# A change to a kernel

A Trainium2 kernel in raw Bass. Each change is traced through the code before it is run; then its result is given, and at the end why.

## The inputs

From the reference program:

~~~python
kernel_name = 'mk_dlrm_tower_d1_rec_r8_fc60b7'
~~~

The reference program's inputs, by name, type and shape:

~~~text
dense_ctx: float32 [512, 16]
ids: int32 [512, 39]
tbl_0: float32 [1250, 16]
tbl_1: float32 [1000, 16]
tbl_2: float32 [1250, 16]
tbl_3: float32 [125000, 16]
tbl_4: float32 [1250, 16]
tbl_5: float32 [1000, 16]
tbl_6: float32 [12500, 16]
tbl_7: float32 [1000, 16]
tbl_8: float32 [12500, 16]
tbl_9: float32 [1000, 16]
tbl_10: float32 [1250, 16]
tbl_11: float32 [1250, 16]
tbl_12: float32 [1000, 16]
tbl_13: float32 [1000, 16]
tbl_14: float32 [125000, 16]
tbl_15: float32 [1250, 16]
tbl_16: float32 [1250, 16]
tbl_17: float32 [1000, 16]
tbl_18: float32 [1250, 16]
tbl_19: float32 [1250, 16]
tbl_20: float32 [1000, 16]
tbl_21: float32 [1250, 16]
tbl_22: float32 [12500, 16]
tbl_23: float32 [125000, 16]
tbl_24: float32 [125000, 16]
tbl_25: float32 [1250, 16]
tbl_26: float32 [1000, 16]
tbl_27: float32 [1000, 16]
tbl_28: float32 [125000, 16]
tbl_29: float32 [125000, 16]
tbl_30: float32 [1000, 16]
tbl_31: float32 [12500, 16]
tbl_32: float32 [125000, 16]
tbl_33: float32 [12500, 16]
tbl_34: float32 [1250, 16]
tbl_35: float32 [1000, 16]
tbl_36: float32 [12500, 16]
tbl_37: float32 [125000, 16]
tbl_38: float32 [12500, 16]
W_top1: float32 [272, 512]
b_top1: float32 [512]
W_top2: float32 [512, 256]
b_top2: float32 [256]
W_top3: float32 [256, 1]
L0_rec_W0: float32 [1521, 128]
L0_rec_W1: float32 [2496, 128]
L0_rec_W2: float32 [2496, 128]
L0_rec_b0: float32 [128]
L0_rec_b1: float32 [128]
L0_rec_b2: float32 [128]
~~~

## The kernel

This version passes the check below.

~~~python
from contextlib import ExitStack
from itertools import cycle
import concourse.bass as bass
import concourse.mybir as mybir
F32 = mybir.dt.float32
F32R = mybir.dt.float32r
I32 = mybir.dt.int32
ALU = mybir.AluOpType
ACT = mybir.ActivationFunctionType
AX_X = mybir.AxisListType.X
P = 128
F = 39
D = 16
B = 512
CB = 32
CN = CB * D
CHUNKS = B // CB
PAIRS = CHUNKS // 2
HALF = 64
L = 128
OFFS = 20
J0 = 3
R0 = J0 * F
T0 = -(-OFFS // J0)
R0_LAST = (OFFS - J0 * (T0 - 1)) * F
T1 = -(-F // 2)
G = 4
H = 2
NG1 = -(-T1 // G)
K0 = -(-T0 // H)
XROWS = 59
NG = 10
GF = P // CB
DOUBLE = 2
C_RING = 4
HL_RING = 2
BY_POOL = 1
TOP = 512
TOP2 = 256
DENSE = 16
def build(nc, table, ids, bases, w0a, w0b, w1s, w1f, w2s, w2f, biases, denseT, wt1, bt1, wt2, bt2, wt3, out):
    ctx = ExitStack()
    with ctx:
        def sb(name, shape, dt=F32):
            return ctx.enter_context(nc.sbuf_tensor(name, shape, dt))
        def bank(name):
            return ctx.enter_context(nc.psum_tensor(name, [P, CN], F32))
        def sem(name):
            return ctx.enter_context(nc.semaphore(name))
        xT = [nc.dram_tensor(f"xT{q}", [XROWS, CN], F32, kind="Internal") for q in range(2)]
        ids_sb = sb("ids_sb", [P, CHUNKS * NG], I32)
        bases_sb = sb("bases_sb", [P, NG], I32)
        rows_sb = sb("rows_sb", [P, 2, NG], I32)
        emb = sb("emb", [P, 2, NG, D])
        xa = sb("xa", [R0, CN])
        xb = sb("xb", [R0, T0, CN])
        xrep = sb("xrep", [P, NG1 + DOUBLE, G, CN])
        zf = sb("zf", [P, C_RING, H, CN])
        hl = sb("hl", [P, HL_RING, 2, H, CN], F32R)
        z0 = sb("z0", [R0, 2, H, CN])
        hl0 = sb("hl0", [R0, K0, 2, H, CN], F32R)
        zb = sb("zb", [P, H, CN])
        hlb = sb("hlb", [P, 2, H, CN], F32R)
        w0_sb = sb("w0_sb", [R0, 2, T0, L], F32R)
        w1_sb = sb("w1_sb", [P, 2, NG1, H, L], F32R)
        w2_sb = sb("w2_sb", [P, 2, NG1, H, L], F32R)
        w1f_sb = sb("w1f_sb", [P, NG1, H, L])
        w2f_sb = sb("w2f_sb", [P, NG1, H, L])
        bias_sb = sb("bias_sb", [P, 3])
        direct01 = sb("direct01", [P, 2, CN])
        direct2 = sb("direct2", [P, CN])
        sums01 = sb("sums01", [P, B])
        sums2 = sb("sums2", [P, B])
        wt3_sb = sb("wt3_sb", [P, TOP2 // P])
        bt1_sb = sb("bt1_sb", [P, TOP // P])
        bt2_sb = sb("bt2_sb", [P, TOP2 // P])
        zf_flat = zf[:].rearrange("p r h n -> p (r h n)")
        NW = NG1 * H * L
        w1_in_sb = zf_flat[:, 0:NW]
        w2_in_sb = zf_flat[:, NW:2 * NW]
        w0f = zf_flat[0:R0, 2 * NW:2 * NW + T0 * L]
        w0_in1 = z0[:, 1].rearrange("p h n -> p (h n)")[:, 0:T0 * L]
        w0f_tiles = w0f.rearrange("p (t l) -> p t l", l=L)
        z_first = [z0[:, 0], z0[:, 1], zb[0:R0], zf[0:R0, 0]]
        xr = [xrep[:, n].rearrange("p g n -> p (g n)") for n in range(DOUBLE)]
        wt1_sb = xr[0][:, 0:2 * TOP].rearrange("p (k m) -> p k m", m=TOP)
        wt2_sb = xr[0][:, 2 * TOP:2 * TOP + TOP // P * TOP2].rearrange("p (k m) -> p k m", m=TOP2)
        wt1d_sb = xr[1][0:DENSE, 0:TOP]
        dense_sb = xr[1][0:DENSE, TOP:TOP + B]
        top1 = zf_flat[:, 0:TOP // P * B].rearrange("p (m b) -> p m b", b=B)
        top2 = zf_flat[:, TOP // P * B:(TOP + TOP2) // P * B].rearrange("p (m b) -> p m b", b=B)
        y_sb = zf_flat[0:1, (TOP + TOP2) // P * B:((TOP + TOP2) // P + 1) * B]
        w_whole = [w0f, w1_in_sb, w2_in_sb]
        w_parts = [[w0_sb[:, s].rearrange("p t l -> p (t l)") for s in range(2)]]
        w_parts += [[w[:, s].rearrange("p g h l -> p (g h l)") for s in range(2)] for w in (w1_sb, w2_sb)]
        acc = [bank("acc0"), bank("acc1")]
        h1 = bank("h1")
        h2 = bank("h2")
        zs = ctx.enter_context(nc.psum_tensor("zs", [P, 2, H, CN], F32))
        ids_in = sem("ids_in")
        small_in = sem("small_in")
        w0_in = sem("w0_in")
        w12_in = sem("w12_in")
        top_in = sem("top_in")
        top_small_in = sem("top_small_in")
        w_step = sem("w_step")
        w_hi = sem("w_hi")
        rows_ready = sem("rows_ready")
        gathers_begun = sem("gathers_begun")
        copies_begun = sem("copies_begun")
        gathered = [sem(f"gathered{q}") for q in range(2)]
        xT_written = [sem(f"xT_written{q}") for q in range(2)]
        x0_loaded = sem("x0_loaded")
        xrep_loaded = [sem(f"xrep_loaded{g}") for g in range(NG1 + DOUBLE)]
        zf_made = sem("zf_made")
        zf_free = sem("zf_free")
        zs_made = sem("zs_made")
        hi_made = sem("hi_made")
        lo_made = sem("lo_made")
        hl_free = sem("hl_free")
        z0_made = sem("z0_made")
        hi0_made = sem("hi0_made")
        lo0_made = sem("lo0_made")
        hl0_free = sem("hl0_free")
        zb_made = sem("zb_made")
        hib_made = sem("hib_made")
        lob_made = sem("lob_made")
        hlb_free = sem("hlb_free")
        h1_ready = sem("h1_ready")
        h2_ready = sem("h2_ready")
        direct01_ready = sem("direct01_ready")
        direct2_ready = sem("direct2_ready")
        sums01_done = sem("sums01_done")
        sums2_done = sem("sums2_done")
        top_done = sem("top_done")
        top_relu = sem("top_relu")
        y_done = sem("y_done")
        y_out = sem("y_out")
        block = ctx.enter_context(nc.Block())
        def group(layer, c, g):
            return c * (2 * NG1) + ((layer - 1) * NG1 + g)
        def split_group(layer, c, g):
            return c * (2 * (NG1 - 1)) + ((layer - 1) * (NG1 - 1) + g - (1 if g > BY_POOL else 0))
        def pool_group(layer, c):
            return c * 2 + (layer - 1)
        def over_pairs(eng, pair):
            pair(0, True, False)
            with eng.Fori(1, PAIRS - 1) as i:
                pair(i, False, False)
            pair(PAIRS - 1, False, True)
        def known(c, *values):
            return isinstance(c, int) and c in values
        def xrep_slot(q, g):
            return q * DOUBLE + g if g < DOUBLE else g + DOUBLE
        def tiles0(k):
            return min(H, T0 - H * k)
        def product0(eng, k, dst):
            n = tiles0(k)
            eng.tensor_tensor(dst[:, 0:n, :], xb[:, H * k:H * k + n, :],
                              xa[:].unsqueeze(1).to_broadcast([R0, n, CN]), ALU.mult).then_inc(z0_made, 1)
        def rest0(eng, c, k):
            n = tiles0(k)
            eng.wait_ge(hi0_made, (c - 1) * K0 + (k + 1))
            eng.tensor_tensor(hl0[:, k, 1, 0:n, :], z0[:, k % 2, 0:n, :], hl0[:, k, 0, 0:n, :].bitcast(F32),
                              ALU.subtract).then_inc(lo0_made, 1)
        @block.sync
        def _(sp):
            sp.dma_start(ids_sb[:], ids).then_inc(ids_in, 16)
            sp.dma_start(bases_sb[:], bases).then_inc(ids_in, 16)
            sp.dma_start(bias_sb[:], biases).then_inc(small_in, 16)
            sp.dma_start(w0f, w0a.rearrange("p t l -> p (t l)")).then_inc(w0_in, 16)
            sp.dma_start(w0_in1, w0b.rearrange("p t l -> p (t l)")).then_inc(w0_in, 16)
            sp.dma_start(w1_in_sb, w1s).then_inc(w12_in, 16)
            sp.dma_start(w2_in_sb, w2s).then_inc(w12_in, 16)
            sp.dma_start(w1f_sb[:].rearrange("p g h l -> p (g h l)"), w1f).then_inc(w12_in, 16)
            sp.dma_start(w2f_sb[:].rearrange("p g h l -> p (g h l)"), w2f).then_inc(w12_in, 16)
            sp.dma_start(wt3_sb[:], wt3).then_inc(top_small_in, 16)
            sp.dma_start(bt1_sb[:], bt1).then_inc(top_small_in, 16)
            sp.dma_start(bt2_sb[:], bt2).then_inc(top_small_in, 16)
            def transpose_x(i, q):
                sp.wait_ge(gathered[q], (i + 1) * (NG * 16))
                sp.sem_inc(copies_begun, 1)
                if not known(i, 0):
                    sp.wait_ge(x0_loaded, (i * 2 + q - 1) * (2 * J0 * 16))
                    sp.sem_inc(copies_begun, 1)
                    for g in range(NG1):
                        sp.wait_ge(xrep_loaded[xrep_slot(q, g)], (i if g < DOUBLE else i * 2 + q - 1) * 32)
                        sp.sem_inc(copies_begun, 1)
                for row0, n0, n1, parts in ((0, 0, NG - 1, P), (0, NG - 1, NG, (F - GF * (NG - 1)) * CB),
                                            (F, 0, (XROWS - F) // GF, P)):
                    dst = bass.AP(tensor=xT[q], offset=(row0 + GF * n0) * CN,
                                  ap=[[D, parts], [GF * CN, n1 - n0], [1, D]])
                    sp.dma_start(dst, emb[0:parts, q, n0:n1, :]).then_inc(xT_written[q], 16)
                sp.wait_ge(xT_written[q], (i + 1) * (3 * 16))
                sp.sem_inc(copies_begun, 1)
            def load_x0(i, q):
                c = i * 2 + q
                if not known(c, 0):
                    sp.wait_ge(z0_made, c * K0)
                for j in range(J0):
                    rows = slice(j * F, (j + 1) * F)
                    sp.dma_start(xa[rows, :], xT[q].ap()[0:F, :]).then_inc(x0_loaded, 16)
                    window = bass.AP(tensor=xT[q], offset=j * CN, ap=[[CN, F], [J0 * CN, T0], [1, CN]])
                    sp.dma_start(xb[rows, :, :], window).then_inc(x0_loaded, 16)
            def load_xrep(i, q, groups):
                c = i * 2 + q
                for g in groups:
                    back = 2 if g < DOUBLE else 1
                    if not (isinstance(c, int) and c < back):
                        if g == BY_POOL:
                            sp.wait_ge(zb_made, pool_group(2, c - back) + 1)
                        else:
                            sp.wait_ge(zs_made, split_group(2, c - back, g) + 1)
                    for a in range(2):
                        src = bass.AP(tensor=xT[q], offset=(2 * G * g + a) * CN,
                                      ap=[[0, HALF], [2 * CN, G], [1, CN]])
                        slot = xrep_slot(q, g)
                        sp.dma_start(xrep[a * HALF:(a + 1) * HALF, slot, :, :], src).then_inc(xrep_loaded[slot], 16)
            early, late = range(DOUBLE), range(DOUBLE, NG1)
            transpose_x(0, 0)
            load_x0(0, 0)
            load_xrep(0, 0, range(0, 2))
            transpose_x(0, 1)
            load_xrep(0, 0, range(2, 3))
            load_x0(0, 1)
            load_xrep(0, 0, range(3, NG1))
            def pair(i, first, last):
                for q in range(2):
                    if last and q == 1:
                        break
                    i1, q1 = (i, 1) if q == 0 else (i + 1, 0)
                    load_xrep(i1, q1, early)
                    if not last:
                        transpose_x(i + 1, q)
                        load_x0(i + 1, q)
                    load_xrep(i1, q1, late)
            over_pairs(sp, pair)
            sp.wait_ge(zb_made, pool_group(2, CHUNKS - 2) + 1)
            sp.wait_ge(zs_made, split_group(2, CHUNKS - 2, 0) + 1)
            sp.dma_start(dense_sb, denseT).then_inc(top_in, 16)
            sp.dma_start(wt1_sb[0:HALF, 0, :], wt1[HALF:P, :]).then_inc(top_in, 16)
            sp.dma_start(wt1_sb[HALF:P, 0, :], wt1[0:HALF, :]).then_inc(top_in, 16)
            sp.dma_start(wt1_sb[:, 1, :], wt1[P:2 * P, :]).then_inc(top_in, 16)
            sp.dma_start(wt1d_sb, wt1[2 * P:, :]).then_inc(top_in, 16)
            sp.dma_start(wt2_sb, wt2.rearrange("(k p) n -> p k n", p=P)).then_inc(top_in, 16)
            sp.wait_ge(y_done, 1)
            sp.dma_start(out.rearrange("b o -> o b"), y_sb).then_inc(y_out, 16)
            sp.wait_ge(y_out, 16)
        @block.gpsimd
        def _(pool):
            def begin_gather(i, q):
                if not known(i, 0):
                    pool.wait_ge(xT_written[q], i * (3 * 16))
                pool.tensor_tensor(rows_sb[:, q, :], ids_sb[:, bass.ds((i * 2 + q) * NG, NG)],
                                   bases_sb[:], ALU.add).then_inc(rows_ready, 1)
                pool.wait_ge(rows_ready, i * 2 + (q + 1))
                pool.sem_inc(gathers_begun, 1)
            def gather(q, gathers):
                for g in gathers:
                    n = min(P, (F - GF * g) * CB)
                    pool.indirect_dma_start(
                        out=emb[0:n, q, g, :], out_offset=None, in_=table,
                        in_offset=bass.IndirectOffsetOnAxis(ap=rows_sb[0:n, q, g:g + 1], axis=0),
                    ).then_inc(gathered[q], 16)
            def product(c, k):
                if k == 0:
                    pool.wait_ge(x0_loaded, (c + 1) * (2 * J0 * 16))
                if not (known(c, 1) and k < 2):
                    pool.wait_ge(lo0_made, (c - 1) * K0 + (k - 1))
                product0(pool, k, z0[:, k % 2])
            def rest_b(layer, c):
                pool.wait_ge(hib_made, pool_group(layer, c) + 1)
                pool.tensor_tensor(hlb[:, 1], zb[:], hlb[:, 0].bitcast(F32), ALU.subtract).then_inc(lob_made, 1)
            pool.wait_ge(ids_in, 32)
            for c in range(3):
                begin_gather(c // 2, c % 2)
                gather(c % 2, range(NG))
            pool.wait_ge(hl0_free, K0)
            def pair(i, first, last):
                for q in range(2):
                    c = i * 2 + q
                    more0 = not (last and q == 1)
                    start = first and q == 0
                    gathers = not known(c, *range(CHUNKS - 3, CHUNKS))
                    if start:
                        product(1, 0)
                        product(1, 1)
                        rest_b(1, 0)
                        rest0(pool, 1, 0)
                        product(1, 2)
                    if more0:
                        rest0(pool, c + 1, 1)
                        product(c + 1, 3)
                    if gathers:
                        begin_gather(i + 1 + q, 1 - q)
                    if more0:
                        rest0(pool, c + 1, 2)
                    if gathers:
                        gather(1 - q, range(0, 1))
                    if not start:
                        rest_b(1, c)
                    if gathers:
                        gather(1 - q, range(1, 2))
                    if more0:
                        rest0(pool, c + 1, 3)
                    if gathers:
                        gather(1 - q, range(2, 6))
                    if not last:
                        product(c + 2, 0)
                    if gathers:
                        gather(1 - q, range(6, NG))
                    rest_b(2, c)
                    if not last:
                        product(c + 2, 1)
                        rest0(pool, c + 2, 0)
                        product(c + 2, 2)
            pair(0, True, False)
            with pool.Fori(1, PAIRS - 2) as i:
                pair(i, False, False)
            pair(PAIRS - 2, False, False)
            pair(PAIRS - 1, False, True)
        @block.vector
        def _(dve):
            h_of = {1: h1, 2: h2}
            def products(dst, layer, c, q, g, half, made):
                in0 = xrep[:, xrep_slot(q, g), half * H:(half + 1) * H, :]
                dve.tensor_tensor(dst, in0, h_of[layer][:].unsqueeze(1).to_broadcast([P, H, CN]),
                                  ALU.mult).then_inc(made, 1)
            def group_products(layer, c, q, g):
                dve.wait_ge(zf_free, group(layer, c, g) + 1)
                products(zf[:, next(zf_slots)], layer, c, q, g, 1, zf_made)
                if g == BY_POOL:
                    if not (known(c, 0) and layer == 1):
                        dve.wait_ge(lob_made, pool_group(layer, c))
                    products(zb[:], layer, c, q, g, 0, zb_made)
                    return
                at = split_group(layer, c, g)
                if not (isinstance(at, int) and at < 2):
                    dve.wait_ge(lo_made, at - 1)
                products(zs[:, made[0] % 2], layer, c, q, g, 0, zs_made)
                made[0] += 1
            def group_rest(layer, c, g, back):
                n = made[0] - 1 - back
                dve.wait_ge(hi_made, split_group(layer, c, g) + 1)
                dve.tensor_tensor(hl[:, n % HL_RING, 1], zs[:, n % 2], hl[:, n % HL_RING, 0].bitcast(F32),
                                  ALU.subtract).then_inc(lo_made, 1)
            def stage(layer, c, q, loaded=None):
                waiting = None
                for g in range(NG1):
                    if loaded is not None:
                        dve.wait_ge(*loaded(g))
                    group_products(layer, c, q, g)
                    if waiting is not None:
                        group_rest(layer, c, waiting, 0 if g == BY_POOL else 1)
                        waiting = None
                    if g != BY_POOL:
                        waiting = g
                group_rest(layer, c, waiting, 0)
            def sum_over_d(sums, direct, c, done):
                dve.tensor_reduce(sums[:, bass.ds(c * CB, CB)],
                                  direct.rearrange("p (b d) -> p b d", d=D), AX_X,
                                  ALU.add).then_inc(done, 1)
            def layer2_sums(c):
                dve.wait_ge(direct2_ready, c + 1)
                sum_over_d(sums2, direct2[:], c, sums2_done)
            def layer01_sums(c, q):
                dve.wait_ge(direct01_ready, (c + 1) * 2)
                sum_over_d(sums01, direct01[:, q], c, sums01_done)
            dve.wait_ge(w0_in, 32)
            dve.tensor_tensor(w0f, w0f, w0_in1, ALU.add).then_inc(w_step, 1)
            dve.wait_ge(w_hi, 3)
            for w, src in zip(w_parts, w_whole):
                dve.tensor_tensor(w[1], src, w[0].bitcast(F32), ALU.subtract).then_inc(w_step, 1)
            dve.wait_ge(x0_loaded, 2 * J0 * 16)
            dve.wait_ge(w_step, 4)
            for k in range(K0):
                product0(dve, k, z_first[k])
            zf_slots = cycle(range(C_RING))
            made = [0]
            def pair(i, first, last):
                for q in range(2):
                    c = i * 2 + q
                    dve.wait_ge(h1_ready, (c + 1) * 2)
                    stage(1, c, q, lambda g: (xrep_loaded[xrep_slot(q, g)],
                                              (i + 1 if g < DOUBLE else c + 1) * 32))
                    if not (first and q == 0):
                        layer2_sums(c - 1)
                        layer01_sums(c - 1, 1 - q)
                    dve.wait_ge(h2_ready, (c + 1) * 2)
                    stage(2, c, q)
            over_pairs(dve, pair)
            layer01_sums(CHUNKS - 1, 1)
            layer2_sums(CHUNKS - 1)
        @block.tensor
        def _(pe):
            pe.sem_inc(zf_free, C_RING)
            pe.sem_inc(hl_free, HL_RING)
            banks = cycle(acc)
            zf_slots = cycle(range(C_RING))
            used = [0]
            def first_layer0():
                bank = next(banks)
                for k in range(K0):
                    pe.wait_ge(z0_made, k + 1)
                    for u in range(tiles0(k)):
                        t = H * k + u
                        rows = R0_LAST if t == T0 - 1 else R0
                        mm = pe.matmul(bank[:], w0f_tiles[0:rows, t, :], z_first[k][0:rows, u, :],
                                       start=(t == 0), stop=(t == T0 - 1))
                    mm.then_inc(hl0_free, 1)
            def layer0(c, bank_read):
                bank = next(banks)
                pe.wait_ge(*bank_read)
                for k in range(K0):
                    n = tiles0(k)
                    pe.wait_ge(hi0_made, (c - 1) * K0 + (k + 1))
                    for part_w, part_z in ((1, 0), (0, 0), (0, 1)):
                        if part_z:
                            pe.wait_ge(lo0_made, (c - 1) * K0 + (k + 1))
                        for u in range(n):
                            t = H * k + u
                            rows = R0_LAST if t == T0 - 1 else R0
                            mm = pe.matmul(bank[:], w0_sb[0:rows, part_w, t, :], hl0[0:rows, k, part_z, u, :],
                                           start=(t == 0 and part_w == 1),
                                           stop=(t == T0 - 1 and part_z == 1))
                    mm.then_inc(hl0_free, 1)
            def layer12(layer, c, bank_read):
                w, wf = ((w1_sb, w1f_sb), (w2_sb, w2f_sb))[layer - 1]
                bank = next(banks)
                pe.wait_ge(*bank_read)
                def split_pass(g, parts, part_w, part_z, stop=False):
                    for u in range(H):
                        mm = pe.matmul(bank[:], w[:, part_w, g, u, :], parts[:, part_z, u, :],
                                       start=False, stop=(stop and u == H - 1))
                    return mm
                def rest_pass(g, back, stop=False):
                    pe.wait_ge(lo_made, split_group(layer, c, g) + 1)
                    split_pass(g, hl[:, (used[0] - 1 - back) % HL_RING], 0, 1, stop).then_inc(hl_free, 1)
                waiting = None
                for g in range(NG1):
                    if g == NG1 - 1:
                        pe.wait_ge(lob_made, pool_group(layer, c) + 1)
                        split_pass(BY_POOL, hlb, 1, 0)
                        split_pass(BY_POOL, hlb, 0, 0)
                        split_pass(BY_POOL, hlb, 0, 1).then_inc(hlb_free, 1)
                    pe.wait_ge(zf_made, group(layer, c, g) + 1)
                    slot = next(zf_slots)
                    for u in range(H):
                        rows = HALF if g == NG1 - 1 and u == H - 1 else P
                        mm = pe.matmul(bank[:], wf[0:rows, g, u, :], zf[0:rows, slot, u, :],
                                       start=(g == 0 and u == 0), stop=False)
                    mm.then_inc(zf_free, 1)
                    if g != BY_POOL:
                        pe.wait_ge(hi_made, split_group(layer, c, g) + 1)
                        parts = hl[:, used[0] % HL_RING]
                        used[0] += 1
                        split_pass(g, parts, 1, 0)
                        split_pass(g, parts, 0, 0)
                    if waiting is not None:
                        rest_pass(waiting, 0 if g == BY_POOL else 1)
                        waiting = None
                    if g != BY_POOL:
                        waiting = g
                rest_pass(waiting, 0, stop=True)
            pe.wait_ge(w_step, 4)
            first_layer0()
            def pair(i, first, last):
                for q in range(2):
                    c = i * 2 + q
                    end = last and q == 1
                    layer12(1, c, (w12_in, 64) if first and q == 0 else (direct01_ready, c * 2 + 1))
                    if not end:
                        layer0(c + 1, (direct01_ready, 1) if first and q == 0 else (direct2_ready, c))
                    layer12(2, c, (direct2_ready, c) if end else (direct01_ready, c * 2 + 2))
            over_pairs(pe, pair)
            pe.wait_ge(top_small_in, 3 * 16)
            pe.wait_ge(top_in, 6 * 16)
            pe.wait_ge(sums01_done, CHUNKS)
            pe.wait_ge(sums2_done, CHUNKS)
            for m in range(TOP // P):
                cols = slice(m * P, (m + 1) * P)
                pe.matmul(zs[:, m // 2, m % 2, :], wt1_sb[:, 0, cols], sums01[:], start=True, stop=False)
                pe.matmul(zs[:, m // 2, m % 2, :], wt1_sb[:, 1, cols], sums2[:], start=False, stop=False)
                pe.matmul(zs[:, m // 2, m % 2, :], wt1d_sb[:, cols], dense_sb, start=False,
                          stop=True).then_inc(top_done, 1)
            pe.wait_ge(direct2_ready, CHUNKS)
            for k in range(TOP // P):
                pe.wait_ge(top_relu, k + 1)
                for m in range(TOP2 // P):
                    mm = pe.matmul(acc[m][:], wt2_sb[:, k, m * P:(m + 1) * P], top1[:, k, :],
                                   start=(k == 0), stop=(k == TOP // P - 1))
                    if k == TOP // P - 1:
                        mm.then_inc(top_done, 1)
            for k in range(TOP2 // P):
                pe.wait_ge(top_relu, TOP // P + k + 1)
                mm = pe.matmul(zs[0:1, 0, 0, :], wt3_sb[:, k:k + 1], top2[:, k, :],
                               start=(k == 0), stop=(k == TOP2 // P - 1))
            mm.then_inc(top_done, 1)
        @block.scalar
        def _(act):
            lo, hi = slice(0, HALF), slice(HALF, P)
            banks = cycle(acc)
            made = [0]
            def relu(dst, src, rows, layer):
                return act.activation(dst, src, ACT.Relu, bias=bias_sb[rows, layer:layer + 1])
            def split0(c, k):
                n = tiles0(k)
                act.wait_ge(hl0_free, (c - 1) * K0 + (k + 1))
                act.wait_ge(z0_made, c * K0 + (k + 1))
                act.copy(hl0[:, k, 0, 0:n, :], z0[:, k % 2, 0:n, :]).then_inc(hi0_made, 1)
            def split12(layer, c, g):
                if g == BY_POOL:
                    if not (known(c, 0) and layer == 1):
                        act.wait_ge(hlb_free, pool_group(layer, c))
                    act.wait_ge(zb_made, pool_group(layer, c) + 1)
                    act.copy(hlb[:, 0], zb[:]).then_inc(hib_made, 1)
                    return
                at = split_group(layer, c, g)
                act.wait_ge(hl_free, at + 1)
                act.wait_ge(zs_made, at + 1)
                act.copy(hl[:, made[0] % HL_RING, 0], zs[:, made[0] % 2]).then_inc(hi_made, 1)
                made[0] += 1
            def layer0(c, q):
                bank = next(banks)
                act.wait_ge(hl0_free, (c + 1) * K0)
                if not known(c, 0):
                    act.wait_ge(zs_made, split_group(1, c - 1, NG1))
                relu(h1[lo, :], bank[lo, :], lo, 0).then_inc(h1_ready, 1)
                relu(h1[hi, :], bank[lo, :], lo, 0).then_inc(h1_ready, 1)
                if not known(c, 0, 1):
                    act.wait_ge(sums01_done, c - 1)
                relu(direct01[hi, q, :], bank[hi, :], hi, 0).then_inc(direct01_ready, 1)
            def layer1(c, q):
                bank = next(banks)
                act.wait_ge(hl_free, split_group(1, c, NG1) + HL_RING)
                if not known(c, 0):
                    act.wait_ge(zs_made, split_group(2, c - 1, NG1))
                relu(h2[lo, :], bank[lo, :], lo, 1).then_inc(h2_ready, 1)
                relu(h2[hi, :], bank[lo, :], lo, 1).then_inc(h2_ready, 1)
                relu(direct01[lo, q, :], bank[hi, :], hi, 1).then_inc(direct01_ready, 1)
            def layer2(c, bank):
                act.wait_ge(hl_free, split_group(2, c, NG1) + HL_RING)
                if not known(c, 0):
                    act.wait_ge(sums2_done, c)
                relu(direct2[:], bank[:], slice(0, P), 2).then_inc(direct2_ready, 1)
            act.wait_ge(small_in, 16)
            act.wait_ge(w12_in, 64)
            act.wait_ge(w_step, 1)
            for w, src in zip(w_parts, w_whole):
                act.copy(w[0], src).then_inc(w_hi, 1)
            layer0(0, 0)
            layer2_bank = [None]
            def pair(i, first, last):
                for q in range(2):
                    c = i * 2 + q
                    start = first and q == 0
                    for g in range(NG1):
                        split12(1, c, g)
                        if start and g:
                            split0(1, g - 1)
                        if g in (0, 2) and not start and not (last and q == 1):
                            split0(c + 1, 2 + g // 2)
                        if g == 2 and not start:
                            layer2(c - 1, layer2_bank[0])
                    layer1(c, q)
                    for g in range(NG1):
                        split12(2, c, g)
                        if g == 2 and not (last and q == 1):
                            layer0(c + 1, 1 - q)
                        if g in (2, 4) and not last:
                            split0(c + 2, g // 2 - 1)
                    layer2_bank[0] = next(banks)
            over_pairs(act, pair)
            layer2(CHUNKS - 1, layer2_bank[0])
            act.wait_ge(top_small_in, 3 * 16)
            for m in range(TOP // P):
                act.wait_ge(top_done, m + 1)
                act.activation(top1[:, m, :], zs[:, m // 2, m % 2, :], ACT.Relu,
                               bias=bt1_sb[:, m:m + 1]).then_inc(top_relu, 1)
            for m in range(TOP2 // P):
                act.wait_ge(top_done, TOP // P + m + 1)
                act.activation(top2[:, m, :], acc[m][:], ACT.Relu,
                               bias=bt2_sb[:, m:m + 1]).then_inc(top_relu, 1)
            act.wait_ge(top_done, TOP // P + TOP2 // P + 1)
            act.copy(y_sb, zs[0:1, 0, 0, :]).then_inc(y_done, 1)
def kernel(**inputs):
    import numpy as np
    import concourse.bacc as bacc
    from concourse.bass_utils import run_bass_kernel_spmd
    a = {n: np.asarray(v) for n, v in inputs.items()}
    tables = [a[f"tbl_{f}"] for f in range(F)]
    first_row = np.cumsum([0] + [t.shape[0] for t in tables[:-1]])
    ids = np.zeros((B, NG * GF), np.int32)
    ids[:, :F] = a["ids"]
    ids = ids.reshape(CHUNKS, CB, NG, GF).transpose(3, 1, 0, 2).reshape(P, CHUNKS * NG)
    bases = np.zeros(NG * GF, np.int32)
    bases[:F] = first_row
    bases = np.repeat(bases.reshape(NG, GF).T, CB, axis=0)
    w0 = a["L0_rec_W0"].reshape(F, F, L)
    w0a = np.zeros((J0, F, T0, L), w0.dtype)
    w0b = np.zeros((J0, F, T0, L), w0.dtype)
    f = np.arange(F)
    for k in range(OFFS):
        t, j = divmod(k, J0)
        w0a[j, :, t] = w0[f, (f + k) % F]
        if k:
            w0b[j, :, t] = w0[(f + k) % F, f]
    w12 = []
    for name in ("L0_rec_W1", "L0_rec_W2"):
        w = np.zeros((NG1 * G * P, L), a[name].dtype)
        w[:F * HALF] = a[name]
        w = w.reshape(NG1, 2, H, P, L).transpose(1, 3, 0, 2, 4).reshape(2, P, NG1 * H * L)
        w12.append((w[0], w[1]))
    arrays = {
        "table": np.concatenate(tables, axis=0),
        "ids": ids,
        "bases": bases,
        "w0a": w0a.reshape(R0, T0, L),
        "w0b": w0b.reshape(R0, T0, L),
        "w1s": w12[0][0],
        "w1f": w12[0][1],
        "w2s": w12[1][0],
        "w2f": w12[1][1],
        "biases": np.stack([a["L0_rec_b0"], a["L0_rec_b1"], a["L0_rec_b2"]], axis=1),
        "denseT": a["dense_ctx"].T,
        "wt1": a["W_top1"],
        "bt1": a["b_top1"].reshape(TOP // P, P).T,
        "wt2": a["W_top2"],
        "bt2": a["b_top2"].reshape(TOP2 // P, P).T,
        "wt3": a["W_top3"].reshape(TOP2 // P, P).T,
    }
    arrays = {n: np.ascontiguousarray(v) for n, v in arrays.items()}
    nc = bacc.Bacc("TRN2", target_bir_lowering=False, num_devices=1)
    args = {n: nc.dram_tensor(n, v.shape, mybir.dt.from_np(v.dtype), kind="ExternalInput").ap()
            for n, v in arrays.items()}
    y = nc.dram_tensor("y", (B, 1), F32, kind="ExternalOutput").ap()
    build(nc, out=y, **args)
    r = run_bass_kernel_spmd(nc, [arrays], core_ids=[0])
    return r.results[0]["y"]
~~~

## The check

Each version is built for the chip and then run in the instruction-level simulator with its race detector on. The run must end, and the outputs must be finite and agree with the reference within bounds. A version can fail by a data race, a semaphore race, a deadlock, NaN or inf, wrong values, a read of memory that it has not written, or a refusal by the build. The simulator fills memory that was never written with NaN and refuses most reads of bytes that still belong to an earlier tile. The race detector takes semaphore waits and drains, with what follows from them, as order. Queue order serves between TensorE's matmuls and transposes, except in the row-tile case below; on another engine it does not order a compute instruction's write after an earlier compute instruction's read, whatever the distance. It also counts as data races, when nothing orders them, two engines on one PSUM bank and 32-partition quadrant, reads included; two matmuls from different row tiles of one tiling mode into one bank and quadrant; and two Pool instructions in which different Q7 cores both read or both write the same 16 partitions, the cores being counted from each operand's start partition. A wait on an engine's compute instruction covers its earlier compute instructions. Most reads of SBUF or PSUM bytes last written under another tensor's name are refused, padding included.

## Change 1, to the kernel above

~~~diff
--- before.py
+++ after.py
@@ -34,7 +34,9 @@
 DOUBLE = 2
 C_RING = 4
 HL_RING = 2
-BY_POOL = 1
+BY_POOL = {1: (1,), 2: (1, 3)}
+POOLS = sum(len(g) for g in BY_POOL.values())
+SPLITS = 2 * NG1 - POOLS
 TOP = 512
 TOP2 = 256
 DENSE = 16
@@ -118,6 +120,7 @@
         hi_made = sem("hi_made")
         lo_made = sem("lo_made")
         hl_free = sem("hl_free")
+        z00_made = sem("z00_made")
         z0_made = sem("z0_made")
         hi0_made = sem("hi0_made")
         lo0_made = sem("lo0_made")
@@ -139,10 +142,12 @@
         block = ctx.enter_context(nc.Block())
         def group(layer, c, g):
             return c * (2 * NG1) + ((layer - 1) * NG1 + g)
+        def pools_before(layer, g):
+            return (len(BY_POOL[1]) if layer == 2 else 0) + sum(1 for b in BY_POOL[layer] if b < g)
         def split_group(layer, c, g):
-            return c * (2 * (NG1 - 1)) + ((layer - 1) * (NG1 - 1) + g - (1 if g > BY_POOL else 0))
-        def pool_group(layer, c):
-            return c * 2 + (layer - 1)
+            return c * SPLITS + ((layer - 1) * NG1 + g - pools_before(layer, g))
+        def pool_group(layer, c, g):
+            return c * POOLS + pools_before(layer, g)
         def over_pairs(eng, pair):
             pair(0, True, False)
             with eng.Fori(1, PAIRS - 1) as i:
@@ -156,8 +161,9 @@
             return min(H, T0 - H * k)
         def product0(eng, k, dst):
             n = tiles0(k)
+            made = z0_made if k else z00_made
             eng.tensor_tensor(dst[:, 0:n, :], xb[:, H * k:H * k + n, :],
-                              xa[:].unsqueeze(1).to_broadcast([R0, n, CN]), ALU.mult).then_inc(z0_made, 1)
+                              xa[:].unsqueeze(1).to_broadcast([R0, n, CN]), ALU.mult).then_inc(made, 1)
         def rest0(eng, c, k):
             n = tiles0(k)
             eng.wait_ge(hi0_made, (c - 1) * K0 + (k + 1))
@@ -196,7 +202,9 @@
             def load_x0(i, q):
                 c = i * 2 + q
                 if not known(c, 0):
-                    sp.wait_ge(z0_made, c * K0)
+                    sp.wait_ge(z00_made, c)
+                    sp.sem_inc(copies_begun, 1)
+                    sp.wait_ge(z0_made, c * (K0 - 1))
                 for j in range(J0):
                     rows = slice(j * F, (j + 1) * F)
                     sp.dma_start(xa[rows, :], xT[q].ap()[0:F, :]).then_inc(x0_loaded, 16)
@@ -207,8 +215,10 @@
                 for g in groups:
                     back = 2 if g < DOUBLE else 1
                     if not (isinstance(c, int) and c < back):
-                        if g == BY_POOL:
-                            sp.wait_ge(zb_made, pool_group(2, c - back) + 1)
+                        if g in BY_POOL[2]:
+                            sp.wait_ge(zb_made, pool_group(2, c - back, g) + 1)
+                        elif g == NG1 - 1:
+                            sp.wait_ge(zf_made, group(2, c - back, g) + 1)
                         else:
                             sp.wait_ge(zs_made, split_group(2, c - back, g) + 1)
                     for a in range(2):
@@ -235,7 +245,7 @@
                         load_x0(i + 1, q)
                     load_xrep(i1, q1, late)
             over_pairs(sp, pair)
-            sp.wait_ge(zb_made, pool_group(2, CHUNKS - 2) + 1)
+            sp.wait_ge(zb_made, pool_group(2, CHUNKS - 2, 1) + 1)
             sp.wait_ge(zs_made, split_group(2, CHUNKS - 2, 0) + 1)
             sp.dma_start(dense_sb, denseT).then_inc(top_in, 16)
             sp.dma_start(wt1_sb[0:HALF, 0, :], wt1[HALF:P, :]).then_inc(top_in, 16)
@@ -268,8 +278,8 @@
                 if not (known(c, 1) and k < 2):
                     pool.wait_ge(lo0_made, (c - 1) * K0 + (k - 1))
                 product0(pool, k, z0[:, k % 2])
-            def rest_b(layer, c):
-                pool.wait_ge(hib_made, pool_group(layer, c) + 1)
+            def rest_b(layer, c, g):
+                pool.wait_ge(hib_made, pool_group(layer, c, g) + 1)
                 pool.tensor_tensor(hlb[:, 1], zb[:], hlb[:, 0].bitcast(F32), ALU.subtract).then_inc(lob_made, 1)
             pool.wait_ge(ids_in, 32)
             for c in range(3):
@@ -279,41 +289,38 @@
             def pair(i, first, last):
                 for q in range(2):
                     c = i * 2 + q
-                    more0 = not (last and q == 1)
                     start = first and q == 0
                     gathers = not known(c, *range(CHUNKS - 3, CHUNKS))
                     if start:
                         product(1, 0)
                         product(1, 1)
-                        rest_b(1, 0)
+                        rest_b(1, 0, 1)
                         rest0(pool, 1, 0)
                         product(1, 2)
-                    if more0:
-                        rest0(pool, c + 1, 1)
-                        product(c + 1, 3)
+                        rest0(pool, 1, 1)
+                        product(1, 3)
+                        rest0(pool, 1, 2)
+                        rest0(pool, 1, 3)
+                        product(2, 0)
                     if gathers:
                         begin_gather(i + 1 + q, 1 - q)
-                    if more0:
-                        rest0(pool, c + 1, 2)
+                        gather(1 - q, range(0, 3))
+                    if not start:
+                        rest_b(1, c, 1)
                     if gathers:
-                        gather(1 - q, range(0, 1))
-                    if not start:
-                        rest_b(1, c)
-                    if gathers:
-                        gather(1 - q, range(1, 2))
-                    if more0:
-                        rest0(pool, c + 1, 3)
-                    if gathers:
-                        gather(1 - q, range(2, 6))
-                    if not last:
-                        product(c + 2, 0)
-                    if gathers:
-                        gather(1 - q, range(6, NG))
-                    rest_b(2, c)
+                        gather(1 - q, range(3, NG))
                     if not last:
                         product(c + 2, 1)
                         rest0(pool, c + 2, 0)
+                    rest_b(2, c, 1)
+                    if not last:
                         product(c + 2, 2)
+                        rest0(pool, c + 2, 1)
+                    rest_b(2, c, 3)
+                    if not last:
+                        product(c + 2, 3)
+                        rest0(pool, c + 2, 2)
+                        rest0(pool, c + 2, 3)
             pair(0, True, False)
             with pool.Fori(1, PAIRS - 2) as i:
                 pair(i, False, False)
@@ -326,16 +333,18 @@
                 in0 = xrep[:, xrep_slot(q, g), half * H:(half + 1) * H, :]
                 dve.tensor_tensor(dst, in0, h_of[layer][:].unsqueeze(1).to_broadcast([P, H, CN]),
                                   ALU.mult).then_inc(made, 1)
-            def group_products(layer, c, q, g):
+            def float_products(layer, c, q, g):
                 dve.wait_ge(zf_free, group(layer, c, g) + 1)
                 products(zf[:, next(zf_slots)], layer, c, q, g, 1, zf_made)
-                if g == BY_POOL:
-                    if not (known(c, 0) and layer == 1):
-                        dve.wait_ge(lob_made, pool_group(layer, c))
+            def split_products(layer, c, q, g):
+                if g in BY_POOL[layer]:
+                    at = pool_group(layer, c, g)
+                    if not known(at, 0):
+                        dve.wait_ge(lob_made, at)
                     products(zb[:], layer, c, q, g, 0, zb_made)
                     return
                 at = split_group(layer, c, g)
-                if not (isinstance(at, int) and at < 2):
+                if not known(at, 0, 1):
                     dve.wait_ge(lo_made, at - 1)
                 products(zs[:, made[0] % 2], layer, c, q, g, 0, zs_made)
                 made[0] += 1
@@ -349,11 +358,16 @@
                 for g in range(NG1):
                     if loaded is not None:
                         dve.wait_ge(*loaded(g))
-                    group_products(layer, c, q, g)
+                    if layer == 2 and g == NG1 - 1:
+                        split_products(layer, c, q, g)
+                        float_products(layer, c, q, g)
+                    else:
+                        float_products(layer, c, q, g)
+                        split_products(layer, c, q, g)
                     if waiting is not None:
-                        group_rest(layer, c, waiting, 0 if g == BY_POOL else 1)
+                        group_rest(layer, c, waiting, 0 if g in BY_POOL[layer] else 1)
                         waiting = None
-                    if g != BY_POOL:
+                    if g not in BY_POOL[layer]:
                         waiting = g
                 group_rest(layer, c, waiting, 0)
             def sum_over_d(sums, direct, c, done):
@@ -386,6 +400,10 @@
                     if not (first and q == 0):
                         layer2_sums(c - 1)
                         layer01_sums(c - 1, 1 - q)
+                        if not last:
+                            dve.wait_ge(lo0_made, c * K0 + 3)
+                            dve.wait_ge(x0_loaded, (c + 3) * (2 * J0 * 16))
+                            product0(dve, 0, z0[:, 0])
                     dve.wait_ge(h2_ready, (c + 1) * 2)
                     stage(2, c, q)
             over_pairs(dve, pair)
@@ -401,7 +419,7 @@
             def first_layer0():
                 bank = next(banks)
                 for k in range(K0):
-                    pe.wait_ge(z0_made, k + 1)
+                    pe.wait_ge(*((z0_made, k) if k else (z00_made, 1)))
                     for u in range(tiles0(k)):
                         t = H * k + u
                         rows = R0_LAST if t == T0 - 1 else R0
@@ -436,13 +454,15 @@
                 def rest_pass(g, back, stop=False):
                     pe.wait_ge(lo_made, split_group(layer, c, g) + 1)
                     split_pass(g, hl[:, (used[0] - 1 - back) % HL_RING], 0, 1, stop).then_inc(hl_free, 1)
+                def pool_passes(g, stop=False):
+                    pe.wait_ge(lob_made, pool_group(layer, c, g) + 1)
+                    split_pass(g, hlb, 1, 0)
+                    split_pass(g, hlb, 0, 0)
+                    split_pass(g, hlb, 0, 1, stop).then_inc(hlb_free, 1)
                 waiting = None
                 for g in range(NG1):
-                    if g == NG1 - 1:
-                        pe.wait_ge(lob_made, pool_group(layer, c) + 1)
-                        split_pass(BY_POOL, hlb, 1, 0)
-                        split_pass(BY_POOL, hlb, 0, 0)
-                        split_pass(BY_POOL, hlb, 0, 1).then_inc(hlb_free, 1)
+                    if g == (NG1 - 1 if layer == 1 else 3):
+                        pool_passes(1)
                     pe.wait_ge(zf_made, group(layer, c, g) + 1)
                     slot = next(zf_slots)
                     for u in range(H):
@@ -450,18 +470,20 @@
                         mm = pe.matmul(bank[:], wf[0:rows, g, u, :], zf[0:rows, slot, u, :],
                                        start=(g == 0 and u == 0), stop=False)
                     mm.then_inc(zf_free, 1)
-                    if g != BY_POOL:
+                    if g not in BY_POOL[layer]:
                         pe.wait_ge(hi_made, split_group(layer, c, g) + 1)
                         parts = hl[:, used[0] % HL_RING]
                         used[0] += 1
                         split_pass(g, parts, 1, 0)
                         split_pass(g, parts, 0, 0)
                     if waiting is not None:
-                        rest_pass(waiting, 0 if g == BY_POOL else 1)
+                        rest_pass(waiting, 0 if g in BY_POOL[layer] else 1)
                         waiting = None
-                    if g != BY_POOL:
+                    if g not in BY_POOL[layer]:
                         waiting = g
-                rest_pass(waiting, 0, stop=True)
+                rest_pass(waiting, 0, stop=(layer == 1))
+                if layer == 2:
+                    pool_passes(3, stop=True)
             pe.wait_ge(w_step, 4)
             first_layer0()
             def pair(i, first, last):
@@ -506,13 +528,17 @@
             def split0(c, k):
                 n = tiles0(k)
                 act.wait_ge(hl0_free, (c - 1) * K0 + (k + 1))
-                act.wait_ge(z0_made, c * K0 + (k + 1))
+                if k == 0:
+                    act.wait_ge(z00_made, c + 1)
+                else:
+                    act.wait_ge(z0_made, c * (K0 - 1) + k)
                 act.copy(hl0[:, k, 0, 0:n, :], z0[:, k % 2, 0:n, :]).then_inc(hi0_made, 1)
             def split12(layer, c, g):
-                if g == BY_POOL:
-                    if not (known(c, 0) and layer == 1):
-                        act.wait_ge(hlb_free, pool_group(layer, c))
-                    act.wait_ge(zb_made, pool_group(layer, c) + 1)
+                if g in BY_POOL[layer]:
+                    at = pool_group(layer, c, g)
+                    if not known(at, 0):
+                        act.wait_ge(hlb_free, at)
+                    act.wait_ge(zb_made, at + 1)
                     act.copy(hlb[:, 0], zb[:]).then_inc(hib_made, 1)
                     return
                 at = split_group(layer, c, g)
@@ -534,12 +560,12 @@
                 bank = next(banks)
                 act.wait_ge(hl_free, split_group(1, c, NG1) + HL_RING)
                 if not known(c, 0):
-                    act.wait_ge(zs_made, split_group(2, c - 1, NG1))
+                    act.wait_ge(zf_made, group(2, c - 1, NG1))
                 relu(h2[lo, :], bank[lo, :], lo, 1).then_inc(h2_ready, 1)
                 relu(h2[hi, :], bank[lo, :], lo, 1).then_inc(h2_ready, 1)
                 relu(direct01[lo, q, :], bank[hi, :], hi, 1).then_inc(direct01_ready, 1)
             def layer2(c, bank):
-                act.wait_ge(hl_free, split_group(2, c, NG1) + HL_RING)
+                act.wait_ge(hlb_free, pool_group(2, c, NG1))
                 if not known(c, 0):
                     act.wait_ge(sums2_done, c)
                 relu(direct2[:], bank[:], slice(0, P), 2).then_inc(direct2_ready, 1)
@@ -558,17 +584,19 @@
                         split12(1, c, g)
                         if start and g:
                             split0(1, g - 1)
-                        if g in (0, 2) and not start and not (last and q == 1):
-                            split0(c + 1, 2 + g // 2)
+                        if g == 0 and not start and not (last and q == 1):
+                            split0(c + 1, 3)
                         if g == 2 and not start:
                             layer2(c - 1, layer2_bank[0])
                     layer1(c, q)
+                    if not last:
+                        split0(c + 2, 0)
                     for g in range(NG1):
                         split12(2, c, g)
                         if g == 2 and not (last and q == 1):
                             layer0(c + 1, 1 - q)
-                        if g in (2, 4) and not last:
-                            split0(c + 2, g // 2 - 1)
+                        if g in (1, 3) and not last:
+                            split0(c + 2, 1 + g // 2)
                     layer2_bank[0] = next(banks)
             over_pairs(act, pair)
             layer2(CHUNKS - 1, layer2_bank[0])
~~~

### Trace

1. Hunks in order.
- `BY_POOL` becomes `{1: (1,), 2: (1, 3)}`, with `POOLS` = 3 and `SPLITS` = 7.
- New semaphore `z00_made`. `split_group` and `pool_group` are re-indexed through a new `pools_before`.
- `product0` increments `z00_made` for k = 0 and `z0_made` otherwise.
- `load_x0` waits on both counters. `load_xrep` waits are remapped (zb for g in 1, 3; zf for g = 4). The final `zb_made` wait is re-indexed.
- Pool: `rest_b` takes g. The pair body is reordered, and `product(c + 2, 0)` leaves it except for a `product(2, 0)` in the start branch.
- Vector: `group_products` is split in two, with swapped order for layer 2, g = 4. A new `product0(dve, 0, z0[:, 0])` follows two waits.
- Tensor: `first_layer0` waits change. `pool_passes` runs twice in layer 2.
- Scalar: `split0`, `split12`, `layer1` and `layer2` waits change, and the `split0` calls move.

2. Numbers: NG1 = 5, K0 = 4, T0 = 7, CHUNKS = 16. In `split_group`, layer 1 gives g = 0, 2, 3, 4 → 0..3 with end 4. Layer 2 gives g = 0, 2, 4 → 4, 5, 6 with end 7. `pool_group` gives 0, then 1 and 2, with end 3. Chunk c starts at 7c and 3c. These are consistent.

3. Does the odd count 7 break ring parity in the loops? The body covers two chunks, so it has 14 split groups. `made[0] % 2` and `used[0] % HL_RING` therefore start each trip at 0. The zf ring advances 20 per pair, a multiple of 4. Closed.

4. `z00_made` has two incrementing engines. Chunk 0 is made by Vector, chunks 1 and 2 by Pool (`product(1, 0)`, `product(2, 0)`), and chunks 3..15 by Vector at c = 1..13. Can Vector's fourth increment overtake Pool's third? At c = 1 Vector waits `lo0_made` ≥ 1·4+3 = 7. That is Pool's `rest0(2, 2)`, which follows `product(2, 0)` and whose completion covers Pool's earlier compute instructions. Ordered.

5. Is `z0[:, 0]` free for Vector's product? It last held chunk c+1, k = 2. Number 7 of `lo0_made` is exactly that subtraction, and it had waited for the Scalar copy through `hi0_made`. Vector also waits `x0_loaded` ≥ (c+3)·96, which is the load of chunk c+2. This new instruction is properly guarded.

6. The removed `product(c + 2, 0)` carried a wait of its own:
`if k == 0: pool.wait_ge(x0_loaded, (c + 1) * (2 * J0 * 16))`.
The hunk around `product` leaves that body unchanged, so k = 1, 2, 3 do not wait on `x0_loaded`. From chunk 3 on Pool never calls k = 0. Does Pool learn in another way that `xa` and `xb` hold the new chunk?

At c = 1 Pool runs `begin_gather(2, 0)`, gathers 0..2, `rest_b(1, 1, 1)`, gathers 3..9, then `product(3, 1)`. This reads `xb[:, 2:4, :]` and `xa`. Each wait ahead of it is taken in turn:
- `xT_written[0]` ≥ 96: chunk 2's copies into `xT[0]`. Chunk 3 uses `xT[1]`.
- `rows_ready`: Pool's own count.
- `hib_made` ≥ 4: Scalar's copy for (layer 1, c = 1, g = 1). It comes from Vector's zb product in `stage(1, 1, 1)`, which precedes Vector's `x0_loaded` wait for chunk 3. That wait stands after the whole of stage 1.
- `lo0_made` ≥ 2·4+0 = 8: Pool's own subtraction for chunk 2, k = 3. Its `hi0_made` wait leads only to Scalar's `split0(2, 3)`.

7. Could that `stage(1, 1, 1)` path imply the load through `xrep_loaded`? At g = 0 and 1 it waits for chunk 1's early slots. SP issues those at the start of pair 0, q = 0. `load_x0(1, 1)`, which is chunk 3, is issued in pair 0, q = 1, after `load_xrep(1, 0, early)` and `transpose_x(1, 1)`. Those earlier xrep completions say nothing about it. No later `xrep_loaded` wait lies behind Pool's `hib_made` either.

8. Does the producer side order the two the other way? `load_x0(1, 1)` waits `z00_made` ≥ 3 and `z0_made` ≥ 9, which cover chunks 0..2 only. It does not wait for `product(3, 1)`, nor should it. So the DMA writes of chunk 3 into `xa` and `xb` and Pool's read of both have no semaphore path between them. The first Pool wait that does imply the load is in `rest0(pool, 3, 0)`: `hi0_made` ≥ 9 comes from Scalar's `split0(3, 0)`, that from `z00_made` ≥ 4, and that from Vector's guarded product. It stands one instruction after `product(3, 1)`. The Trainium skill's DMA page makes the completion semaphore at its full count the sign that data has landed; Pool has not waited on it.

9. Do later trips differ? At any middle c, `product(c + 2, 1)` again comes before `rest0(pool, c + 2, 0)`, with `rest_b(1, c, 1)` before it. `begin_gather` there waits for chunk c+1's copies, not chunk c+2's load. The last such case is c = 13. The k = 2 and k = 3 products follow the `rest0`, so they are ordered.

10. Deadlock at c = 1: Vector needs `lo0_made` 7 and chunk 3's load. Scalar's `split0(2, 2)` runs at g = 3 of layer 2, c = 0, so 7 is reached. The load needs chunk 3's gather (Pool, c = 0) and chunk 1's late xrep loads, which need zs and zb 3 and zf 10, all from c = 0. Pool's `rest0(3, 0)` needs Scalar after `layer1(1)`, and Vector's stage 2 zb product for g = 1 needs only `lob_made` 4 from `rest_b(1, 1, 1)`. No cycle.

11. Layer 2, g = 3 reuses `zb` and `hlb`. Vector waits `lob_made` ≥ 3c+2 and Scalar waits `hlb_free` ≥ 3c+2. Tensor runs `pool_passes(1)` at the head of g = 3, before any wait for that group, so it can supply the latter. `pool_passes(3, stop=True)` ends the group, and `layer2` waits `hlb_free` ≥ 3c+3, so the bank is read after all its matmuls. Closed.

12. `h2` overwrite: `zf_made` ≥ `group(2, c-1, 5)` = 10c. In layer 2 the zf product of g = 4 is now last, so this covers the split product too. The g = 4 xrep reload waits the same last product. Closed.

13. Weighing: indices, rings, counters and bank order hold. The fault is the lost `x0_loaded` wait on Pool: `product(3, 1)` reads `xa` and `xb` unordered against the DMA load of chunk 3. The missing order holds on every schedule, whether or not the data happens to land in time, so a detector working from semaphore order should report it before any values are compared. Forecast: a data race in SBUF between Pool and the x0 load.

Verdict before the run: it fails with a data race (chance of passing: 4 in 100).

### Result

The version failed with a data race.

~~~text
RaceCondition: Single-core race (core 0)
WRITE(xa) without proper synchronization with prior op READ(xa) which is Pool instruction #81, but this WRITE is only synchronized with Pool instructions through #66. The current op is SDMA packets on HWDGE queue of SP (qSPDynamicHW) engines 0,1,2,3,4,5,6,7,8,9,10,11,12 (#66 on engine 0).
Prior Instruction I-593 :  PL TensorTensor wait:S[lo0_made]>=8 out=[dt.float32@z0_set+1024:[[2048, 117], [1, 1024]]] in=[dt.float32@xb_set+1024:[[3584, 117], [1, 1024]], dt.float32@xa_set:[[512, 117], [0, 2], [1, 512]]] op=AluOpType.mult  update:S[z0_made]++1
Current Instruction I-172 :  SP DMACopy wait:S[z0_made]>=9 out=[dt.float32@xa_set:[[512, 39], [1, 512]]] in=[dt.float32@xT1_set:[[512, 39], [1, 512]]] queue=qSPDynamicHW mode=Copy oob_is_err=True cce_op=AluOpType.bypass single_packet=False ant_dge_precooked=True  update:S[x0_loaded]+=16
~~~

## Trying a fix

Step 6 found this fault and step 8 its missing path. Pool #81 (I-593), with `lo0_made` >= 8, is `product(3, 1)`; I-172, with `z0_made` >= 9, writes chunk 3 into `xa` and covers Pool only through #66. Pool needs its own `x0_loaded` wait before k = 1.

~~~diff
--- before.py
+++ after.py
@@ -274,5 +274,5 @@
                     ).then_inc(gathered[q], 16)
             def product(c, k):
-                if k == 0:
+                if k < 2:
                     pool.wait_ge(x0_loaded, (c + 1) * (2 * J0 * 16))
                 if not (known(c, 1) and k < 2):
~~~

`product(3, 1)` now waits for `x0_loaded` >= 384, every x0 load through chunk 3, and k = 2 and 3 follow it on Pool; later chunks likewise. Chunks 1 and 2 only repeat a wait already met. The load of chunk 3 needs `z00_made` 3, `z0_made` 9 and its gather, all supplied before this wait, so no cycle appears. A second fault hidden by the early stop is the main risk, but rings, counters and bank order recount well. Chance of passing: 90 in 100.

The patched version passed the check.

The run confirms that `if k < 2:` closes the race and that nothing else shows in the simulator; the patched version was not run on a chip. It cures the fault and keeps the change whole; on chunks 1 and 2 the added wait is redundant. "Pool needs its own `x0_loaded` wait" is too strong: `rest0(pool, c + 2, 0)` placed before `product(c + 2, 1)` would order the reads too, but that was not run.

## Why change 1 failed

A read of a loaded buffer has to stand behind the load's full completion count, as the Trainium skill's DMA page has it. Before the change, `product(c + 2, 0)` made that wait on Pool, and k = 1 to 3 followed it there. A chip would be exposed too, since none of Pool's waits ahead of `product(3, 1)` implies the load of chunk 3; whether a given run reads stale rows is timing.

The trace in hindsight. The forecast was right. Step 6 decided it, and steps 7 and 8 rightly shut the other paths.

Step 10 is false in a detail: "zs and zb 3 and zf 10". For chunk 1 the late groups are g = 2, 3, 4, whose counts are zs ≥ 6, zb ≥ 3 and zf ≥ 10. The source, c = 0, stands, and so does the absence of a cycle.

The patched version passes, which bears out steps 10 to 12 on deadlock, `hlb` reuse and `h2`, in the simulator only.

To carry over. When the instruction that carries a load wait moves to another engine, check that the first remaining reader of the loaded buffers on the old engine still waits on that load, directly or through a chain of semaphores.
